# A change to a kernel

A Trainium2 kernel in raw Bass. Each change is traced through the code before it is run; then its result is given, and at the end why.

## The inputs

From the reference program:

~~~python
kernel_name = 'mk_seq_preln_d1_jaxref_r8_28c167'
~~~

The reference program's inputs, by name, type and shape:

~~~text
L0_attn_hidden_states: float32 [4, 1024, 256]
L0_attn_in_proj_w: float32 [768, 256]
L0_attn_dt_proj_w: float32 [256, 128]
L0_attn_dt_proj_b: float32 [256]
L0_attn_A_log: float32 [256, 32]
L0_attn_D_param: float32 [256]
L0_attn_out_proj_w: float32 [256, 256]
L0_attn_gate_w: float32 [704, 256]
L0_attn_up_w: float32 [704, 256]
L0_attn_down_w: float32 [256, 704]
L0_attn_norm1_w: float32 [256]
L0_attn_norm2_w: float32 [256]
L0_ffn_W1: float32 [1024, 256]
L0_ffn_W2: float32 [256, 1024]
L0_ffn_W3: float32 [1024, 256]
~~~

## The kernel

This version passes the check below. Parts that the changes do not touch are left out, as marked.

~~~python
from contextlib import ExitStack
import concourse.bass as bass
from concourse import mybir
F32 = mybir.dt.float32
F32R = mybir.dt.float32r
ALU = mybir.AluOpType
ACT = mybir.ActivationFunctionType
P = 128
D = 256
KD = D // P
SEQ = 1024
T = 512
SUB = T // P
TILES = 4 * SEQ // T
NS = 32
GH = 4
UH = 32
U = 2 * UH
FF = 704
GB = 5
H = 1024
HB = H // P
EPS = 1e-5
LAST = TILES - 1
def unit_channel(u):
    j = u % UH
    return 8 * (j % 4) + j // 4
PRE = {"uT", "dtr", "xb", "dtp0", "dtp1", "c0"}
MID = {"z", "c1"}
WIDE = 1.8
PLAN = ([("c1", 0, 2, 1.2)]
        + [("uT", k, 4, .2) for k in range(2)]
        + [("dtr", 0, 2, 1.2)]
        + [("out", k, 4, .43) for k in range(2)]
        + [("z", 0, 2, WIDE), ("xb", 0, 2, WIDE)]
        + [("hT", k, 4, .11) for k in range(2)]
        + [s for f in range(GB) for s in (("gate", f, 2, .86), ("up", f, 2, .86))] + [("gate", GB, 2, .86)]
        + [("down", k, 12, .43) for k in range(2)]
        + [("z", 1, 2, WIDE), ("c0", 0, 2, WIDE)]
        + [("xT", k, 4, .11) for k in range(2)]
        + [s for f in range(HB) for s in (("w1", f, 2, .86), ("w3", f, 2, .86))
           + ((("dtp0", 0, 1, .86),) if f == 1 else ())]
        + [("dtp1", 0, 1, .86)]
        + [("w2", k, 16, .43) for k in range(2)])
GAP = 5
AFTER = {("uT", 0): (None, 2), ("out", 0): (None, 4), ("hT", 0): (("out", 1), GAP), ("xT", 0): (("down", 1), GAP)}
RING = 3
FIRST_SLOT, LAST_SLOT = 0, 62
X_SLOT = 58
XL_SLOT = 4
SUM_COST = .9
# ... lines 52 to 56 left out
    for q, (stage, k, n, c) in enumerate(PLAN):
        if (stage, k) in AFTER:
# ... lines 59 to 69 left out
STEPS, ENDS = next(placed for placed in (place_steps(r / 100) for r in range(120, 300)) if placed)
USES = len(PLAN) + (-len(PLAN)) % RING
BANK = {step[:2]: q % RING for q, step in enumerate(PLAN)}
def build(nc, x, in_w, dt_w, dt_b, a_log, d_par, out_w, gu_w, down_w, n1, n2, w1, w3, w2, ident, pick, ysel, had, out):
    with ExitStack() as ctx:
        def sb(name, shape, dt=F32):
            return ctx.enter_context(nc.sbuf_tensor(name, shape, dt))
        def bank(name):
            return ctx.enter_context(nc.psum_tensor(name, [P, T], F32))
        def sem(name):
            return ctx.enter_context(nc.semaphore(name))
        in_s = sb("in_s", [P, KD, 6, P])
        dtw_s = sb("dtw_s", [P, 2, P])
        out_s = sb("out_s", [P, 2, D])
        gu_s = sb("gu_s", [P, KD, 2 * GB + 1, P])
        down_s = sb("down_s", [P, GB + 1, D])
        w1_s = sb("w1_s", [P, KD, H])
        w3_s = sb("w3_s", [P, KD, H])
        w2_s = sb("w2_s", [P, HB, D])
        ident_s = sb("ident_s", [P, P])
        pick_s = sb("pick_s", [P, 64 * NS], F32R)
        ysel_s = sb("ysel_s", [P, 60])
        an_s = sb("an_s", [P, U])
        par_s = sb("par_s", [P, 8])
# ... lines 94 to 104 left out
        tok = sb("tok", [P, SUB, D])
        uT_s = sb("uT_s", [P, 2, KD, T])
        kept = sb("kept", [P, 2, 2, SUB])
# ... lines 108 to 113 left out
        st_dt = sb("st_dt", [P, 2, T], F32R)
        st_dx = sb("st_dx", [P, 2, T], F32R)
        res = sb("res", [P, SUB, D])
        xo = sb("xo", [P, SUB, D])
        nT = sb("nT", [P, KD, T])
        th_s = sb("th_s", [P, 2, T])
        had_s = th_s[:, 0, 0:P]
        hd_s = sb("hd_s", [P, HB, T])
        m5_s = sb("m5_s", [P, T])
        bn = sb("bn", [P, 3, SUB, 6])
        mv = sb("mv", [P, 2, SUB, 2])
        ve = sb("ve", [P, 3, 8])
        rs = sb("rs", [P, 3, 8])
        nm = sb("nm", [P, 2, 8])
        mb = sb("mb", [P, 2, 8])
        sq = sb("sq", [P, SUB])
        p_dt = [bank(f"p_dt{k}") for k in range(2)]
        p_dx = [bank(f"p_dx{k}") for k in range(2)]
        p_y = bank("p_y")
        ring = [bank(f"p_r{k}") for k in range(RING)]
        l_w = {w: sem(f"l_{w}") for w in ("a", "b", "c", "d", "e")}
        l_x, l_xo, l_xrep, l_out = sem("l_x"), sem("l_xo"), sem("l_xrep"), sem("l_out")
        l_k = [sem(f"l_k{h}") for h in range(2)]
        l_b = [sem(f"l_b{h}") for h in range(2)]
        w_in, w_gu, w_out, w_an, w_zero, w_pick, w_had, w_w2, w_w2c = (
            sem(f"w_{n}") for n in ("in", "gu", "out", "an", "zero", "pick", "had", "w2", "w2c"))
        pe_dt, pe_dx, pe_y = sem("pe_dt"), sem("pe_dx"), sem("pe_y")
        mm = {s: sem(f"mm_{s}") for s in ("uT", "dtr", "xb", "dtp", "z", "c0", "c1", "out", "hT", "gate", "up", "down", "xT",
                                         "w1", "w3", "w2")}
        a_dA, a_u, a_uT, a_xl, a_dtr, a_xb = (sem(f"a_{n}") for n in ("dA", "u", "uT", "xl", "dtr", "xb"))
        a_c = [sem(f"a_c{h}") for h in range(2)]
        a_abs, a_rel, a_e, a_l, a_dth, a_dxh, a_zt = (sem(f"a_{n}") for n in
                                                     ("abs", "rel", "e", "l", "dth", "dxh", "zt"))
        a_sq, a_hn, a_hT, a_gt, a_xn, a_xT, a_ft = (sem(f"a_{n}") for n in
                                                          ("sq", "hn", "hT", "gt", "xn", "xT", "ft"))
        v_bt, v_sc, v_st, v_mv, v_ve, v_zs, v_w, v_ln, v_c, v_dtl, v_dxl, v_kept = (sem(f"v_{n}") for n in
                                                               ("bt", "sc", "st", "mv", "ve", "zs", "w", "ln", "c", "dtl", "dxl", "kept"))
        v_yf, v_yz, v_h, v_ms, v_ga, v_mh, v_x1, v_st2, v_mv2, v_ve2 = (
            sem(f"v_{n}") for n in ("yf", "yz", "h", "ms", "ga", "mh", "x1", "st2", "mv2", "ve2"))
        v_fa, v_hd, v_o = sem("v_fa"), sem("v_hd"), sem("v_o")
        g_rr, g_rr2, g_car = sem("g_rr"), sem("g_rr2"), sem("g_car")
        g_hc, g_r, g_r2, g_r3, g_s, g_dt, g_dx, g_hx = (sem(f"g_{n}") for n in
                                                            ("hc", "r", "r2", "r3", "s", "dt", "dx", "hx"))
        x_t = x.rearrange("b s d -> (b s) d")
        out_t = out.rearrange("b s d -> (b s) d")
        def rows(dram, t):
            return dram[bass.ds(t * T, T), :].rearrange("(s p) d -> p s d", p=P)
        def bodies(eng, body):
            body(-1, 1, True, False, False)
            body(0, 0, True, True, False)
            body(1, 1, True, True, True)
            with eng.Fori(1, LAST // 2) as pair:
                body(pair * 2, 0, True, True, True)
                body(pair * 2 + 1, 1, True, True, True)
            body(LAST - 1, 0, True, True, True)
            body(LAST, 1, False, True, True)
            body(LAST + 1, 0, False, False, True)
        def known(i):
            return isinstance(i, int)
        def from_tile(i, least):
            return not known(i) or i >= least
        block = ctx.enter_context(nc.Block())
        @block.sync
        def _(sp):
            sp.dma_start(par_s[:, 0:2], n1).then_inc(l_w["a"], 16)
            sp.dma_start(par_s[:, 2:4], n2).then_inc(l_w["a"], 16)
            sp.dma_start(par_s[:, 4:6], dt_b).then_inc(l_w["a"], 16)
            sp.dma_start(par_s[:, 6:8], d_par).then_inc(l_w["a"], 16)
            sp.dma_start(in_s[:, :, :, :], in_w).then_inc(l_w["b"], 16)
            sp.dma_start(ident_s[:, :], ident).then_inc(l_w["c"], 16)
            sp.dma_start(dtw_s[:, :, :], dt_w).then_inc(l_w["c"], 16)
            sp.dma_start(an_s[:, :], a_log).then_inc(l_w["c"], 16)
            sp.dma_start(hd_s[:, 0:4, :].rearrange("p a b -> p (a b)"), pick).then_inc(l_w["c"], 16)
            sp.dma_start(ysel_s[:, :], ysel).then_inc(l_w["c"], 16)
            sp.dma_start(tok[:, :, :], rows(x_t, 0)).then_inc(l_x, 16)
            def body(i, par, pre, units, post):
                nt = i + 1
                if known(i) and i == -1:
                    sp.dma_start(had_s, had).then_inc(l_w["d"], 16)
                    sp.wait_ge(w_pick, 1)
                    sp.dma_start(hd_s[:, 0:4, :].rearrange("p a (b d) -> p (a b) d", d=D), w2).then_inc(l_w["d"], 16)
                    sp.dma_start(out_s[:, :, :], out_w).then_inc(l_w["e"], 16)
                    sp.dma_start(gu_s[:, :, :, :], gu_w).then_inc(l_w["e"], 16)
                    sp.dma_start(down_s[:, 0:GB, :], down_w[:, 0:GB, :]).then_inc(l_w["e"], 16)
                    sp.dma_start(down_s[0:64, GB, :], down_w[0:64, GB, :]).then_inc(l_w["e"], 16)
                    sp.dma_start(w1_s[:, :, :], w1).then_inc(l_w["e"], 16)
                    sp.dma_start(w3_s[:, :, :], w3).then_inc(l_w["e"], 16)
                if post:
                    if from_tile(i - 1, 1):
                        sp.wait_ge(l_out, (i - 1) * 16)
                    sp.dma_start(xo[:, :, :], rows(x_t, i - 1)).then_inc(l_xo, 16)
                if pre:
                    sp.wait_ge(a_xb, nt + 1)
                    for h in range(2):
                        for g in range(GH):
                            sp.dma_start(xr_s[g:P:GH, 1 - par, h, :], xb_s[NS * h:NS * h + NS, :])\
                              .then_inc(l_xrep, 16)
                    for h in range(2):
                        if h == 1 and (not known(i) or nt < LAST):
                            sp.dma_start(tok[:, :, :], rows(x_t, nt + 1)).then_inc(l_x, 16)
                        if units:
                            sp.wait_ge(v_bt, i * U + UH * (h + 1))
                        for g in range(GH):
                            sp.dma_start(b_s[NS * g:NS * g + NS, h, :], xb_s[64 + NS * h:96 + NS * h, :])\
                              .then_inc(l_b[h], 16)
                        sp.wait_ge(a_dth, nt * 2 + h + 1)
                        sp.wait_ge(v_dtl, nt * 2 + h + 1)
                        sp.wait_ge(a_dxh, nt * 2 + h + 1)
                        sp.wait_ge(v_dxl, nt * 2 + h + 1)
                        if units:
                            sp.wait_ge(pe_dt, i * U + UH * (h + 1))
                        for k, st in ((kdt, st_dt), (kdx, st_dx)):
                            for part in range(2):
                                for q in range(2):
                                    sp.dma_start(k[64 * part:64 * part + 64, h, q, :].bitcast(F32),
                                                 st[64 * q:64 * q + 64, part, :].bitcast(F32)).then_inc(l_k[h], 16)
            bodies(sp, body)
            sp.wait_ge(l_out, 16 * TILES)
        @block.tensor
        def _(pe):
            freed = {"uT": (a_uT, 2), "dtr": (a_dtr, 1), "xb": (a_xb, 1), "dtp0": (a_rel, 2), "dtp1": (a_rel, 2),
                     "z": (v_zs, 2), "c0": (a_c[0], 1), "c1": (a_c[1], 1), "out": (v_h, 2), "hT": (a_hT, 2), "gate": (v_ga, GB + 1),
                     "up": (v_mh, GB + 1), "down": (v_x1, 2), "xT": (a_xT, 2), "w1": (v_fa, HB), "w3": (v_hd, HB),
                     "w2": (v_o, 2)}
            def done(stage, k, tile):
                s, per = freed[stage]
                k = {"dtp1": 1}.get(stage, k)
                if (stage, k) == ("gate", GB):
                    s = v_mh
                pe.wait_ge(s, tile * per + k + 1)
            def tile_of(stage, i):
                return i + 1 if stage in PRE else i if stage in MID else i - 1
            def bank_free(q, i, on):
# ... lines 247 to 257 left out
                if from_tile(i, 2):
                    stage = [PLAN[p] for p in uses if PLAN[p][0] not in PRE | MID][-1][0]
                    s, per = freed[stage]
                    pe.wait_ge(s, (i - 1) * per)
            def spread(i, u):
                h, p = u // UH, unit_channel(u)
# ... lines 264 to 275 left out
            def sum_states(i, m):
                pe.wait_ge(g_hc, i * U + 4 * m + 4)
                if m % 8 == 0 and (m or from_tile(i, 1)):
                    pe.wait_ge(v_yf, i * 2 + m // 8)
                for j in range(4):
                    u = 4 * m + j
                    row = unit_channel(u) % 8
                    last = nc.tensor.matmul(p_y[32 * j:32 * j + 32, :], ysel_s[:, 28 - 4 * row:60 - 4 * row],
                                            h_s[:, u % 8, :], start=(m % 8 == 0), stop=(m % 8 == 7))
                last.then_inc(pe_y, 1)
            def dense(q, j, i, par, on):
# ... lines 287 to 296 left out
                elif stage in ("dtr", "xb", "c0", "c1", "z"):
                    blk = {"dtr": 0, "xb": 1, "c0": 2, "c1": 3, "z": 4}[stage] + k
                    pe.wait_ge(a_uT, t * 2 + j + 1)
                    u_par = 1 - par if stage in PRE else par
                    ins = nc.tensor.matmul(ps[:, :], in_s[:, j, blk, :], uT_s[:, u_par, j, :],
                                           start=(j == 0), stop=(j == 1))
                elif stage in ("dtp0", "dtp1"):
                    pe.wait_ge(a_dtr, t + 1)
                    ins = nc.tensor.matmul(ps[:, :], dtw_s[:, int(stage[3]), :], dtr_s[:, :], start=True, stop=True)
                elif stage == "out":
                    s, c = 2 * k + j // 2, j % 2
                    if j == 0:
                        pe.wait_ge(v_yz, t * 2 + 2)
                    ins = nc.tensor.matmul(ps[:, D * (j // 2):D * (j // 2) + D], zs_s[:, c, P * s:P * s + P],
                                           out_s[:, c, :], start=(c == 0), stop=(c == 1))
                elif stage in ("gate", "up"):
                    blk = 2 * k + (stage == "up")
                    pe.wait_ge(a_hT, t * 2 + j + 1)
                    ins = nc.tensor.matmul(ps[:, :], gu_s[:, j, blk, :], nT[:, j, :], start=(j == 0), stop=(j == 1))
                elif stage == "down":
                    s, f = 2 * k + j // 6, j % 6
                    if k == 0:
                        pe.wait_ge(v_mh, t * 6 + f + 1)
                    src = m5_s[:, P * s:P * s + P] if f == GB else hd_s[:, f, P * s:P * s + P]
                    ins = nc.tensor.matmul(ps[:, D * (j // 6):D * (j // 6) + D], src, down_s[:, f, :],
                                           start=(f == 0), stop=(f == GB))
                elif stage in ("w1", "w3"):
                    w = w1_s if stage == "w1" else w3_s
                    pe.wait_ge(a_xT, t * 2 + j + 1)
                    ins = nc.tensor.matmul(ps[:, :], w[:, j, P * k:P * k + P], nT[:, j, :],
                                           start=(j == 0), stop=(j == 1))
                else:
                    s, f = 2 * k + j // 8, j % 8
                    if k == 0:
                        pe.wait_ge(v_hd, t * 8 + f + 1)
                    ins = nc.tensor.matmul(ps[:, D * (j // 8):D * (j // 8) + D], hd_s[:, f, P * s:P * s + P],
                                           w2_s[:, f, :], start=(f == 0), stop=(f == HB - 1))
                if j == n - 1:
                    ins.then_inc(mm[stage[:3] if stage[:3] == "dtp" else stage], 1)
            def transform_w2():
                pe.wait_ge(w_had, 6)
                pe.wait_ge(a_c[0], 1)
                pe.wait_ge(a_rel, 2)
                for k in range(4):
                    ps = ring[k] if k < RING else p_y
                    nc.tensor.matmul(ps[:, :], had_s, hd_s[:, 4 + k, :], start=True, stop=True).then_inc(w_w2, 1)
            def body(i, par, pre, units, post):
                def on(stage):
                    return pre if stage in PRE else units if stage in MID else post
                for u in range(U):
                    if known(i) and i == -1 and u == ENDS["dtp1", 0] + 1:
                        transform_w2()
                    if known(i) and i == 0 and u == 0:
                        pe.wait_ge(w_w2c, 4)
                        pe.wait_ge(w_out, 2)
                        pe.wait_ge(w_gu, 2)
                        pe.wait_ge(w_zero, 4)
                    if (units if u + 2 < U else pre):
                        spread(i + (u + 2) // U, (u + 2) % U)
# ... lines 356 to 359 left out
                    for q, j in STEPS.get(u, []):
                        if on(PLAN[q][0]):
                            dense(q, j, i, par, on)
            pe.wait_ge(w_pick, 1)
            pe.wait_ge(w_in, 2)
            pe.wait_ge(l_w["c"], 80)
            bodies(pe, body)
        @block.scalar
        def _(act):
            A = nc.scalar.activation
            act.wait_ge(l_w["a"], 64)
            act.wait_ge(l_w["b"], 16)
            for k in range(KD):
                A(in_s[:, k, :, :], in_s[:, k, :, :], ACT.Copy, scale=par_s[:, k:k + 1]).then_inc(w_in, 1)
            act.wait_ge(l_w["c"], 80)
            A(an_s[:, :], an_s[:, :], ACT.Exp).then_inc(w_an, 1)
            act.wait_ge(w_an, 1)
            A(an_s[:, :], an_s[:, :], ACT.Copy, scale=-1.0).then_inc(w_an, 1)
            act.wait_ge(w_an, 2)
            def scale_weights():
                act.wait_ge(l_w["e"], 96)
                act.wait_ge(w_zero, 4)
                A(out_s[:, :, :], out_s[:, :, :], ACT.Copy, scale=0.5).then_inc(w_out, 1)
                A(down_s[:, :, :], down_s[:, :, :], ACT.Copy, scale=0.5).then_inc(w_out, 1)
                for k in range(KD):
                    A(gu_s[:, k, :, :], gu_s[:, k, :, :], ACT.Copy, scale=par_s[:, 2 + k:3 + k]).then_inc(w_gu, 1)
            def keep_w2():
                for k in range(4):
                    act.wait_ge(w_w2, k + 1)
                    src = (ring[k] if k < RING else p_y)[:, :].rearrange("p (b d) -> p b d", d=D)
                    A(w2_s[:, 2 * k:2 * k + 2, :], src, ACT.Copy).then_inc(w_w2c, 1)
            def decay(i, u):
                act.wait_ge(pe_dt, i * U + u + 1)
                c = UH * (u // UH) + unit_channel(u)
                A(p_dt[u % 2][:, :], p_dt[u % 2][:, :], ACT.Exp, scale=an_s[:, c:c + 1]).then_inc(a_dA, 1)
            def normalise(dst, src, scale, bias, signal):
                for s in range(SUB):
                    if bias is None:
                        ins = A(dst[:, s, :], src[:, s, :], ACT.Copy, scale=scale[:, s:s + 1])
                    else:
                        ins = A(dst[:, s, :], src[:, s, :], ACT.Identity, scale=scale[:, s:s + 1],
                                bias=bias[:, s:s + 1])
                ins.then_inc(signal, 1)
            def softplus(t, u, h):
                s0 = ENDS[f"dtp{h}", 0]
                m = t * 2 + h
                if u == s0 + 1:
                    act.wait_ge(mm["dtp"], m + 1)
                    if h or from_tile(t, 1):
                        act.wait_ge(v_c, m)
                        act.wait_ge(g_dt, m)
                        if h == 0:
                            act.wait_ge(v_yz, m - 1)
                    v = ring[BANK[f"dtp{h}", 0]][:, :]
                    A(sp_e[:, :], v, ACT.Abs, bias=par_s[:, 4 + h:5 + h]).then_inc(a_abs, 1)
                    A(sp_r[:, :], v, ACT.Relu, bias=par_s[:, 4 + h:5 + h]).then_inc(a_rel, 1)
                    act.wait_ge(a_abs, m + 1)
                    A(sp_e[:, :], sp_e[:, :], ACT.Exp, scale=-1.0).then_inc(a_e, 1)
                if u == s0 + 3:
                    act.wait_ge(v_w, m + 1)
                    if h or from_tile(t, 1):
                        act.wait_ge(v_dtl, m)
                    A(sp_l[:, :], sp_w[:, :], ACT.Ln).then_inc(a_l, 1)
                if u == s0 + 8:
                    if h:
                        act.wait_ge(l_k[0], (t + 1) * 128)
                    elif from_tile(t, 1):
                        act.wait_ge(l_k[1], t * 128)
                    act.wait_ge(g_dt, m + 1)
                    A(st_dt[:, 0, :], sp_l[:, :], ACT.Copy).then_inc(a_dth, 1)
                    act.wait_ge(g_dx, m + 1)
                    A(st_dx[:, 0, :], sp_w[:, :], ACT.Copy).then_inc(a_dxh, 1)
            def body(i, par, pre, units, post):
                nt, pt, other = i + 1, i - 1, 1 - par
                for u in range(U):
                    if known(i) and i == -1 and u == ENDS["dtp0", 0] + 5:
                        scale_weights()
                    if known(i) and i == -1 and u == ENDS["dtp1", 0] + 5:
                        keep_w2()
                    if (units if u + 1 < U else pre):
                        decay(i + (u + 1) // U, (u + 1) % U)
                    if units:
                        for k in range(2):
                            if u == ENDS["z", k] + 1:
                                act.wait_ge(mm["z"], i * 2 + k + 1)
                                if from_tile(i, 1):
                                    act.wait_ge(mm["out"], i * 2)
                                A(zs_s[:, k, :], ring[BANK["z", k]][:, :], ACT.Tanh, scale=0.5).then_inc(a_zt, 1)
                        if u == ENDS["c1", 0] + 1:
                            act.wait_ge(mm["c1"], i + 1)
                            if from_tile(i, 1):
                                act.wait_ge(g_hc, i * U)
                            A(c_s[:, 1, :], ring[BANK["c1", 0]][:, :], ACT.Copy).then_inc(a_c[1], 1)
                    if pre:
                        if u == 0:
                            act.wait_ge(g_r, nt + 1)
                            normalise(tok, tok, rs[:, 0, SUB:], mb[:, 0, SUB:], a_u)
                        for k in range(2):
                            if u == ENDS["uT", k] + 1:
                                act.wait_ge(mm["uT"], nt * 2 + k + 1)
                                if from_tile(i, 1):
                                    act.wait_ge(mm["z"], i * 2)
                                A(uT_s[:, other, k, :], ring[BANK["uT", k]][:, :], ACT.Copy).then_inc(a_uT, 1)
                        if u == ENDS["c0", 0] + 1:
                            act.wait_ge(mm["c0"], nt + 1)
# ... lines 465 to 481 left out
                    if post:
                        if u == XL_SLOT:
                            act.wait_ge(l_xo, (pt + 1) * 16)
                            act.wait_ge(v_kept, pt + 1)
                            if from_tile(pt, 1):
                                act.wait_ge(a_xn, pt)
                                act.wait_ge(v_o, pt * 2)
                            normalise(res, xo, kept[:, other, 0, :], kept[:, other, 1, :], a_xl)
                        for k in range(2):
                            if u == ENDS["out", k] + 1:
                                act.wait_ge(v_h, pt * 2 + k + 1)
                                if k == 0 and from_tile(pt, 1):
                                    act.wait_ge(v_hd, pt * HB)
                                for s in (2 * k, 2 * k + 1):
                                    ins = A(th_s[:, s // 2, D * (s % 2):D * (s % 2) + D], res[:, s, :], ACT.Square,
                                            accum_out=sq[:, s:s + 1])
                                ins.then_inc(a_sq, 1)
                    if post:
                        if u == ENDS["out", 1] + 3:
                            act.wait_ge(g_r2, pt + 1)
                            if pre:
                                act.wait_ge(mm["uT"], nt * 2 + 2)
                            normalise(tok, res, rs[:, 1, :], None, a_hn)
                        for k in range(2):
                            if u == ENDS["hT", k] + 1:
                                act.wait_ge(mm["hT"], pt * 2 + k + 1)
                                if from_tile(pt, 1):
                                    act.wait_ge(mm["w3"], pt * HB)
                                A(nT[:, k, :], ring[BANK["hT", k]][:, :], ACT.Copy).then_inc(a_hT, 1)
                            if u == ENDS["xT", k] + 1:
                                act.wait_ge(mm["xT"], pt * 2 + k + 1)
                                act.wait_ge(mm["gate"], (pt + 1) * (GB + 1))
                                A(nT[:, k, :], ring[BANK["xT", k]][:, :], ACT.Copy).then_inc(a_xT, 1)
                        for f in range(GB + 1):
                            if u == ENDS["gate", f] + 1:
                                act.wait_ge(mm["gate"], pt * (GB + 1) + f + 1)
                                if f >= 2:
                                    act.wait_ge(v_mh, pt * (GB + 1) + f - 1)
                                elif from_tile(pt, 1):
                                    act.wait_ge(v_hd, pt * HB)
                                n = 64 if f == GB else P
                                A(th_s[0:n, f % 2, :], ring[BANK["gate", f]][0:n, :], ACT.Tanh, scale=0.5)\
                                    .then_inc(a_gt, 1)
                        if u == ENDS["down", 1] + 2:
                            act.wait_ge(g_r3, pt + 1)
                            act.wait_ge(mm["hT"], pt * 2 + 2)
                            normalise(tok, res, rs[:, 2, :], mb[:, 1, :], a_xn)
                        for f in range(HB):
                            if u == ENDS["w1", f] + 1:
                                act.wait_ge(mm["w1"], pt * HB + f + 1)
                                if f >= 2:
                                    act.wait_ge(v_hd, pt * HB + f - 1)
                                else:
                                    act.wait_ge(v_mh, (pt + 1) * (GB + 1))
                                A(th_s[:, f % 2, :], ring[BANK["w1", f]][:, :], ACT.Tanh, scale=0.5)\
                                    .then_inc(a_ft, 1)
            bodies(act, body)
        @block.vector
        def _(dve):
            V = nc.vector
# ... lines 542 to 548 left out
            def butterflies():
                dve.wait_ge(l_w["d"], 32)
                for n, d in enumerate((4, 2, 1)):
                    if n:
                        dve.wait_ge(w_had, 2 * n)
                    a, b = (0, 4) if n % 2 == 0 else (4, 0)
                    src, dst = (hd_s[:, o:o + 4, :].rearrange("p a (b c) -> p (a b c)", c=D)
                                .rearrange("p (o two e) -> p o two e", two=2, e=d * D) for o in (a, b))
                    V.tensor_tensor(dst[:, :, 0, :], src[:, :, 0, :], src[:, :, 1, :], ALU.add).then_inc(w_had, 1)
                    V.tensor_tensor(dst[:, :, 1, :], src[:, :, 0, :], src[:, :, 1, :], ALU.subtract)\
                        .then_inc(w_had, 1)
            def drive(i, u):
                h = u // UH
                n = i * U + u
                if u % UH == 0:
                    dve.wait_ge(l_b[h], (i + 1) * 64)
                dve.wait_ge(pe_dx, n + 1)
                if u >= 4 or from_tile(i, 1):
                    dve.wait_ge(v_sc, n - 3)
                V.tensor_tensor(bt_s[:, u % 4, :], p_dx[u % 2][:, :], b_s[:, h, :], ALU.mult)\
                    .then_inc(v_bt, 1)
            def scan(i, par, u):
                n = i * U + u
                dve.wait_ge(a_dA, n + 1)
                dve.wait_ge(v_bt, n + 1)
                if u >= 8 or from_tile(i, 1):
                    dve.wait_ge(pe_y, i * (U // 4) + u // 4 - 1)
                if par:
                    dve.wait_ge(g_car, (i - 1) * (U // 2) + u + 1)
                V.tensor_tensor_scan(h_s[:, u % 8, :], p_dt[u % 2][:, :], bt_s[:, u % 4, :],
                                     carry[:, u:u + 1] if par else 0.0, ALU.mult, ALU.add).then_inc(v_sc, 1)
            def gate_y(t, par, h):
                m = t * 2 + h
                dve.wait_ge(pe_y, t * (U // 4) + 8 * h + 8)
                dve.wait_ge(g_dt, min(t + 1 + h, TILES) * 2 if known(t) else (t + 1 + h) * 2)
                V.scalar_tensor_tensor(out=sp_r[:, :], in0=xr_s[:, par, h, :], scalar=par_s[:, 6 + h:7 + h],
                                       in1=p_y[:, :], op0=ALU.mult, op1=ALU.add).then_inc(v_yf, 1)
            def gate_z(t, par, h):
                dve.wait_ge(v_yf, t * 2 + h + 1)
                dve.wait_ge(v_zs, t * 2 + h + 1)
                V.tensor_tensor(zs_s[:, h, :], sp_r[:, :], zs_s[:, h, :], ALU.mult).then_inc(v_yz, 1)
            def x_stats(t, s):
                if s == 0:
                    dve.wait_ge(l_x, (t + 1) * 16)
                if from_tile(t, 1):
                    dve.wait_ge(v_ve, t)
                for k in (s, s + 1):
                    V.bn_stats(bn[:, 0, k, :], tok[:, k, :]).then_inc(v_st, 1)
            def x_moments(t):
                dve.wait_ge(v_st, t * 4 + 4)
                V.tensor_copy(nm[:, 1, 4:5], half_s[:, 0:1])
                for s in range(SUB):
                    V.bn_aggr(mv[:, 0, s, :], bn[:, 0, s, :]).then_inc(v_mv, 1)
                dve.wait_ge(v_mv, t * 4 + 4)
                if from_tile(t, 1):
                    dve.wait_ge(g_r, t)
                V.tensor_scalar(ve[:, 0, 0:SUB], mv[:, 0, :, 1], EPS, None, ALU.add)
                V.tensor_scalar(ve[:, 0, SUB:], mv[:, 0, :, 1], 1.0 + EPS, EPS * EPS, ALU.mult, ALU.add)
                V.tensor_scalar(nm[:, 0, 0:SUB], mv[:, 0, :, 0], -1.0, None, ALU.mult)
                V.tensor_scalar(nm[:, 0, SUB:], mv[:, 0, :, 0], -1.0, None, ALU.mult).then_inc(v_ve, 1)
            def body(i, par, pre, units, post):
                nt, pt, other = i + 1, i - 1, 1 - par
                for u in range(U):
                    if known(i) and i == -1 and u == ENDS["dtr", 0]:
                        butterflies()
                    if pre and (not known(i) or nt < LAST):
                        if u in (X_SLOT, X_SLOT + 1):
                            x_stats(nt + 1, 2 * (u - X_SLOT))
                        if u == X_SLOT + 2:
                            x_moments(nt + 1)
                    if (units if u + 1 < U else pre):
                        drive(i + (u + 1) // U, (u + 1) % U)
# ... lines 621 to 625 left out
                    if units:
                        for k in range(2):
                            if u == ENDS["z", k] + 2:
                                dve.wait_ge(a_zt, i * 2 + k + 1)
                                V.scalar_tensor_tensor(out=zs_s[:, k, :], in0=zs_s[:, k, :], scalar=1.0,
                                                       in1=ring[BANK["z", k]][:, :], op0=ALU.add, op1=ALU.mult)\
                                    .then_inc(v_zs, 1)
                    if pre:
                        if u == XL_SLOT + 1:
# ... lines 635 to 669 left out
                    if post:
                        for k in range(2):
                            two = slice(2 * k, 2 * k + 2)
                            def view(stage):
                                return ring[BANK[stage, k]][:, :].rearrange("p (s d) -> p s d", d=D)
                            if u == ENDS["out", k] + 1:
                                dve.wait_ge(mm["out"], pt * 2 + k + 1)
                                dve.wait_ge(a_xl, pt + 1)
                                V.tensor_tensor(res[:, two, :], view("out"), res[:, two, :], ALU.add)\
                                    .then_inc(v_h, 1)
                            if u == ENDS["down", k] + 1:
                                dve.wait_ge(mm["down"], pt * 2 + k + 1)
                                dve.wait_ge(g_hx, pt * 2 + k + 1)
                                V.tensor_tensor(res[:, two, :], view("down"), res[:, two, :], ALU.add)\
                                    .then_inc(v_x1, 1)
                                dve.wait_ge(v_x1, pt * 2 + k + 1)
                                for s in (2 * k, 2 * k + 1):
                                    V.bn_stats(bn[:, 1, s, :], res[:, s, :]).then_inc(v_st2, 1)
                                if k == 1:
                                    dve.wait_ge(v_st2, pt * 4 + 4)
                                    V.tensor_copy(nm[:, 1, 5:6], half_s[:, 0:1])
                                    for s in range(SUB):
                                        V.bn_aggr(mv[:, 1, s, :], bn[:, 1, s, :]).then_inc(v_mv2, 1)
                            if u == min(ENDS["w2", k] + 2, U - 1):
                                dve.wait_ge(mm["w2"], pt * 2 + k + 1)
                                dve.wait_ge(g_hx, pt * 2 + 2)
                                V.tensor_tensor(xo[:, two, :], view("w2"), res[:, two, :], ALU.add)\
                                    .then_inc(v_o, 1)
                        if u == ENDS["out", 1] + 2:
                            dve.wait_ge(a_sq, pt * 2 + 2)
# ... lines 700 to 703 left out
                        if u == ENDS["down", 1] + 1:
# ... lines 705 to 707 left out
                            V.tensor_scalar(ve[:, 2, 0:SUB], mv[:, 1, :, 1], EPS, None, ALU.add)
                            V.tensor_scalar(nm[:, 1, 0:SUB], mv[:, 1, :, 0], -1.0, None, ALU.mult).then_inc(v_ve2, 1)
                        for f in range(GB + 1):
                            m = pt * (GB + 1) + f
# ... lines 712 to 738 left out
                                V.tensor_tensor(hd_s[:, f, :], th_s[:, f % 2, :], ring[BANK["w3", f]][:, :],
                                                ALU.mult).then_inc(v_hd, 1)
# ... lines 741 to 745 left out
        def _(pool):
            G = nc.gpsimd
            pool.wait_ge(w_zero, 4)
            def x_norm(t):
                pool.wait_ge(v_ve, t + 1)
                if from_tile(t, 1):
                    pool.wait_ge(v_kept, t)
                    pool.wait_ge(a_u, t)
                G.tensor_tensor(rs[:, 0, :], ve[:, 0, :], half_s[:, :], ALU.pow).then_inc(g_rr, 1)
                pool.wait_ge(g_rr, t + 1)
                G.tensor_tensor(mb[:, 0, :], nm[:, 0, :], rs[:, 0, :], ALU.mult).then_inc(g_r, 1)
# ... lines 757 to 815 left out
def kernel(**inputs):
# ... lines 817 to 819 left out
    def arr(name):
        return np.asarray(inputs["L0_" + name])
    def blocks(w, cols):
        return w.reshape(-1, P, cols).transpose(1, 0, 2)
# ... lines 824 to 826 left out
    gate, up = arr("attn_gate_w").T, arr("attn_up_w").T
    gu = np.concatenate([w[:, f * P:min(f * P + P, FF)] for f in range(GB + 1) for w in (gate, up)], axis=1)
    down = np.zeros(((GB + 1) * P, D), np.float32)
# ... lines 830 to 856 left out
    for name, a in data.items():
        arrays[f"in_{name}"] = np.ascontiguousarray(a)
        args[name] = nc.dram_tensor(f"in_{name}", a.shape, F32, kind="ExternalInput").ap()
    args["out"] = nc.dram_tensor("out_0", (4, SEQ, D), F32, kind="ExternalOutput").ap()
# ... lines 861 to 864 left out
~~~

## The check

Each version is built for the chip and then run in the instruction-level simulator with its race detector on. The run must end, and the outputs must be finite and agree with the reference within bounds. A version can fail by a data race, a semaphore race, a deadlock, NaN or inf, wrong values, a read of memory that it has not written, or a refusal by the build. The simulator fills memory that was never written with NaN and refuses most reads of bytes that still belong to an earlier tile. The race detector takes semaphore waits and drains, with what follows from them, as order. Queue order serves between TensorE's matmuls and transposes, except in the row-tile case below; on another engine it does not order a compute instruction's write after an earlier compute instruction's read, whatever the distance. It also counts as data races, when nothing orders them, two engines on one PSUM bank and 32-partition quadrant, reads included; two matmuls from different row tiles of one tiling mode into one bank and quadrant; and two Pool instructions in which different Q7 cores both read or both write the same 16 partitions, the cores being counted from each operand's start partition. A wait on an engine's compute instruction covers its earlier compute instructions. Most reads of SBUF or PSUM bytes last written under another tensor's name are refused, padding included.

## Change 1, to the kernel above

~~~diff
--- before.py
+++ after.py
@@ -34,12 +34,12 @@
         + [("out", k, 4, .43) for k in range(2)]
         + [("z", 0, 2, WIDE), ("xb", 0, 2, WIDE)]
         + [("hT", k, 4, .11) for k in range(2)]
-        + [s for f in range(GB) for s in (("gate", f, 2, .86), ("up", f, 2, .86))] + [("gate", GB, 2, .86)]
+        + [s for f in range(GB) for s in (("gate", f, 2, .86), ("up", f, 2, .86))
+           + ((("dtp0", 0, 1, .86),) if f == 3 else ())] + [("gate", GB, 2, .86)]
         + [("down", k, 12, .43) for k in range(2)]
         + [("z", 1, 2, WIDE), ("c0", 0, 2, WIDE)]
         + [("xT", k, 4, .11) for k in range(2)]
-        + [s for f in range(HB) for s in (("w1", f, 2, .86), ("w3", f, 2, .86))
-           + ((("dtp0", 0, 1, .86),) if f == 1 else ())]
+        + [s for f in range(HB) for s in (("w1", f, 6, .216), ("w3", f, 6, .216))]
         + [("dtp1", 0, 1, .86)]
         + [("w2", k, 16, .43) for k in range(2)])
 GAP = 5
@@ -83,8 +83,10 @@
         out_s = sb("out_s", [P, 2, D])
         gu_s = sb("gu_s", [P, KD, 2 * GB + 1, P])
         down_s = sb("down_s", [P, GB + 1, D])
-        w1_s = sb("w1_s", [P, KD, H])
-        w3_s = sb("w3_s", [P, KD, H])
+        w1h_s = sb("w1h_s", [P, KD, H], F32R)
+        w3h_s = sb("w3h_s", [P, KD, H], F32R)
+        w1l_s = sb("w1l_s", [P, KD, H], F32R)
+        w3l_s = sb("w3l_s", [P, KD, H], F32R)
         w2_s = sb("w2_s", [P, HB, D])
         ident_s = sb("ident_s", [P, P])
         pick_s = sb("pick_s", [P, 64 * NS], F32R)
@@ -119,6 +121,7 @@
         th_s = sb("th_s", [P, 2, T])
         had_s = th_s[:, 0, 0:P]
         hd_s = sb("hd_s", [P, HB, T])
+        w13 = [hd_s[:, o:o + 4, :].rearrange("p a b -> p (a b)").rearrange("p (k h) -> p k h", k=KD) for o in (0, 4)]
         m5_s = sb("m5_s", [P, T])
         bn = sb("bn", [P, 3, SUB, 6])
         mv = sb("mv", [P, 2, SUB, 2])
@@ -131,12 +134,12 @@
         p_dx = [bank(f"p_dx{k}") for k in range(2)]
         p_y = bank("p_y")
         ring = [bank(f"p_r{k}") for k in range(RING)]
-        l_w = {w: sem(f"l_{w}") for w in ("a", "b", "c", "d", "e")}
+        l_w = {w: sem(f"l_{w}") for w in ("a", "b", "c", "d", "e", "f")}
         l_x, l_xo, l_xrep, l_out = sem("l_x"), sem("l_xo"), sem("l_xrep"), sem("l_out")
         l_k = [sem(f"l_k{h}") for h in range(2)]
         l_b = [sem(f"l_b{h}") for h in range(2)]
-        w_in, w_gu, w_out, w_an, w_zero, w_pick, w_had, w_w2, w_w2c = (
-            sem(f"w_{n}") for n in ("in", "gu", "out", "an", "zero", "pick", "had", "w2", "w2c"))
+        w_in, w_gu, w_out, w_an, w_zero, w_pick, w_had, w_w2, w_w2c, w_hi, w_lo = (
+            sem(f"w_{n}") for n in ("in", "gu", "out", "an", "zero", "pick", "had", "w2", "w2c", "hi", "lo"))
         pe_dt, pe_dx, pe_y = sem("pe_dt"), sem("pe_dx"), sem("pe_y")
         mm = {s: sem(f"mm_{s}") for s in ("uT", "dtr", "xb", "dtp", "z", "c0", "c1", "out", "hT", "gate", "up", "down", "xT",
                                          "w1", "w3", "w2")}
@@ -146,8 +149,8 @@
                                                      ("abs", "rel", "e", "l", "dth", "dxh", "zt"))
         a_sq, a_hn, a_hT, a_gt, a_xn, a_xT, a_ft = (sem(f"a_{n}") for n in
                                                           ("sq", "hn", "hT", "gt", "xn", "xT", "ft"))
-        v_bt, v_sc, v_st, v_mv, v_ve, v_zs, v_w, v_ln, v_c, v_dtl, v_dxl, v_kept = (sem(f"v_{n}") for n in
-                                                               ("bt", "sc", "st", "mv", "ve", "zs", "w", "ln", "c", "dtl", "dxl", "kept"))
+        v_bt, v_sc, v_st, v_mv, v_ve, v_zs, v_w, v_ln, v_c, v_dtl, v_dxl, v_kept, v_xTl = (sem(f"v_{n}") for n in
+                                                               ("bt", "sc", "st", "mv", "ve", "zs", "w", "ln", "c", "dtl", "dxl", "kept", "xTl"))
         v_yf, v_yz, v_h, v_ms, v_ga, v_mh, v_x1, v_st2, v_mv2, v_ve2 = (
             sem(f"v_{n}") for n in ("yf", "yz", "h", "ms", "ga", "mh", "x1", "st2", "mv2", "ve2"))
         v_fa, v_hd, v_o = sem("v_fa"), sem("v_hd"), sem("v_o")
@@ -196,8 +199,10 @@
                     sp.dma_start(gu_s[:, :, :, :], gu_w).then_inc(l_w["e"], 16)
                     sp.dma_start(down_s[:, 0:GB, :], down_w[:, 0:GB, :]).then_inc(l_w["e"], 16)
                     sp.dma_start(down_s[0:64, GB, :], down_w[0:64, GB, :]).then_inc(l_w["e"], 16)
-                    sp.dma_start(w1_s[:, :, :], w1).then_inc(l_w["e"], 16)
-                    sp.dma_start(w3_s[:, :, :], w3).then_inc(l_w["e"], 16)
+                if known(i) and i == 0:
+                    sp.wait_ge(w_w2, 4)
+                    sp.dma_start(w13[0], w1).then_inc(l_w["f"], 16)
+                    sp.dma_start(w13[1], w3).then_inc(l_w["f"], 16)
                 if post:
                     if from_tile(i - 1, 1):
                         sp.wait_ge(l_out, (i - 1) * 16)
@@ -233,7 +238,7 @@
         def _(pe):
             freed = {"uT": (a_uT, 2), "dtr": (a_dtr, 1), "xb": (a_xb, 1), "dtp0": (a_rel, 2), "dtp1": (a_rel, 2),
                      "z": (v_zs, 2), "c0": (a_c[0], 1), "c1": (a_c[1], 1), "out": (v_h, 2), "hT": (a_hT, 2), "gate": (v_ga, GB + 1),
-                     "up": (v_mh, GB + 1), "down": (v_x1, 2), "xT": (a_xT, 2), "w1": (v_fa, HB), "w3": (v_hd, HB),
+                     "up": (v_mh, GB + 1), "down": (v_x1, 2), "xT": (v_xTl, 2), "w1": (v_fa, HB), "w3": (v_hd, HB),
                      "w2": (v_o, 2)}
             def done(stage, k, tile):
                 s, per = freed[stage]
@@ -321,10 +326,14 @@
                     ins = nc.tensor.matmul(ps[:, D * (j // 6):D * (j // 6) + D], src, down_s[:, f, :],
                                            start=(f == 0), stop=(f == GB))
                 elif stage in ("w1", "w3"):
-                    w = w1_s if stage == "w1" else w3_s
-                    pe.wait_ge(a_xT, t * 2 + j + 1)
-                    ins = nc.tensor.matmul(ps[:, :], w[:, j, P * k:P * k + P], nT[:, j, :],
-                                           start=(j == 0), stop=(j == 1))
+                    hi, lo = (w1h_s, w1l_s) if stage == "w1" else (w3h_s, w3l_s)
+                    kd, w, x_low = ((0, hi, 0), (0, lo, 0), (1, hi, 0), (1, lo, 0), (0, hi, 1), (1, hi, 1))[j]
+                    if x_low:
+                        pe.wait_ge(v_xTl, t * 2 + kd + 1)
+                    else:
+                        pe.wait_ge(a_xT, t * 2 + kd + 1)
+                    part = st_dx[:, kd, :] if x_low else st_dt[:, kd, :]
+                    ins = nc.tensor.matmul(ps[:, :], w[:, kd, P * k:P * k + P], part, start=(j == 0), stop=(j == 5))
                 else:
                     s, f = 2 * k + j // 8, j % 8
                     if k == 0:
@@ -346,6 +355,8 @@
                 for u in range(U):
                     if known(i) and i == -1 and u == ENDS["dtp1", 0] + 1:
                         transform_w2()
+                    if known(i) and i == 1 and u == 0:
+                        pe.wait_ge(w_lo, 2)
                     if known(i) and i == 0 and u == 0:
                         pe.wait_ge(w_w2c, 4)
                         pe.wait_ge(w_out, 2)
@@ -377,7 +388,7 @@
             A(an_s[:, :], an_s[:, :], ACT.Copy, scale=-1.0).then_inc(w_an, 1)
             act.wait_ge(w_an, 2)
             def scale_weights():
-                act.wait_ge(l_w["e"], 96)
+                act.wait_ge(l_w["e"], 64)
                 act.wait_ge(w_zero, 4)
                 A(out_s[:, :, :], out_s[:, :, :], ACT.Copy, scale=0.5).then_inc(w_out, 1)
                 A(down_s[:, :, :], down_s[:, :, :], ACT.Copy, scale=0.5).then_inc(w_out, 1)
@@ -408,8 +419,8 @@
                     if h or from_tile(t, 1):
                         act.wait_ge(v_c, m)
                         act.wait_ge(g_dt, m)
-                        if h == 0:
-                            act.wait_ge(v_yz, m - 1)
+                    if h and from_tile(t, 1) or from_tile(t, 2):
+                        act.wait_ge(v_yz, m - 2)
                     v = ring[BANK[f"dtp{h}", 0]][:, :]
                     A(sp_e[:, :], v, ACT.Abs, bias=par_s[:, 4 + h:5 + h]).then_inc(a_abs, 1)
                     A(sp_r[:, :], v, ACT.Relu, bias=par_s[:, 4 + h:5 + h]).then_inc(a_rel, 1)
@@ -421,6 +432,8 @@
                         act.wait_ge(v_dtl, m)
                     A(sp_l[:, :], sp_w[:, :], ACT.Ln).then_inc(a_l, 1)
                 if u == s0 + 8:
+                    if h and from_tile(t, 2):
+                        act.wait_ge(mm["w3"], (t - 1) * HB)
                     if h:
                         act.wait_ge(l_k[0], (t + 1) * 128)
                     elif from_tile(t, 1):
@@ -436,6 +449,9 @@
                         scale_weights()
                     if known(i) and i == -1 and u == ENDS["dtp1", 0] + 5:
                         keep_w2()
+                    if known(i) and i == 0 and u in (10, 14):
+                        act.wait_ge(l_w["f"], 32)
+                        A((w1h_s if u == 10 else w3h_s)[:, :, :], w13[0 if u == 10 else 1], ACT.Copy).then_inc(w_hi, 1)
                     if (units if u + 1 < U else pre):
                         decay(i + (u + 1) // U, (u + 1) % U)
                     if units:
@@ -506,12 +522,15 @@
                             if u == ENDS["hT", k] + 1:
                                 act.wait_ge(mm["hT"], pt * 2 + k + 1)
                                 if from_tile(pt, 1):
-                                    act.wait_ge(mm["w3"], pt * HB)
+                                    act.wait_ge(mm["gate"], pt * (GB + 1))
                                 A(nT[:, k, :], ring[BANK["hT", k]][:, :], ACT.Copy).then_inc(a_hT, 1)
                             if u == ENDS["xT", k] + 1:
                                 act.wait_ge(mm["xT"], pt * 2 + k + 1)
-                                act.wait_ge(mm["gate"], (pt + 1) * (GB + 1))
-                                A(nT[:, k, :], ring[BANK["xT", k]][:, :], ACT.Copy).then_inc(a_xT, 1)
+                                if pre:
+                                    act.wait_ge(l_k[0], (nt + 1) * 128)
+                                else:
+                                    act.wait_ge(l_k[1], TILES * 128)
+                                A(st_dt[:, k, :], ring[BANK["xT", k]][:, :], ACT.Copy).then_inc(a_xT, 1)
                         for f in range(GB + 1):
                             if u == ENDS["gate", f] + 1:
                                 act.wait_ge(mm["gate"], pt * (GB + 1) + f + 1)
@@ -580,7 +599,7 @@
             def gate_y(t, par, h):
                 m = t * 2 + h
                 dve.wait_ge(pe_y, t * (U // 4) + 8 * h + 8)
-                dve.wait_ge(g_dt, min(t + 1 + h, TILES) * 2 if known(t) else (t + 1 + h) * 2)
+                dve.wait_ge(g_dt, min(m + 3, TILES * 2) if known(t) else m + 3)
                 V.scalar_tensor_tensor(out=sp_r[:, :], in0=xr_s[:, par, h, :], scalar=par_s[:, 6 + h:7 + h],
                                        in1=p_y[:, :], op0=ALU.mult, op1=ALU.add).then_inc(v_yf, 1)
             def gate_z(t, par, h):
@@ -611,6 +630,11 @@
                 for u in range(U):
                     if known(i) and i == -1 and u == ENDS["dtr", 0]:
                         butterflies()
+                    if known(i) and i == 0 and u in (12, 16):
+                        dve.wait_ge(w_hi, 1 if u == 12 else 2)
+                        hi, w = (w1h_s, w1l_s) if u == 12 else (w3h_s, w3l_s)
+                        V.tensor_tensor(w[:, :, :], w13[0 if u == 12 else 1], hi[:, :, :].bitcast(F32), ALU.subtract)\
+                            .then_inc(w_lo, 1)
                     if pre and (not known(i) or nt < LAST):
                         if u in (X_SLOT, X_SLOT + 1):
                             x_stats(nt + 1, 2 * (u - X_SLOT))
@@ -690,6 +714,11 @@
                                     V.tensor_copy(nm[:, 1, 5:6], half_s[:, 0:1])
                                     for s in range(SUB):
                                         V.bn_aggr(mv[:, 1, s, :], bn[:, 1, s, :]).then_inc(v_mv2, 1)
+                            if u == ENDS["xT", k] + 1:
+                                dve.wait_ge(a_xT, pt * 2 + k + 1)
+                                V.tensor_tensor(st_dx[:, k, :], ring[BANK["xT", k]][:, :],
+                                                st_dt[:, k, :].bitcast(F32), ALU.subtract)\
+                                    .then_inc(v_xTl, 1)
                             if u == min(ENDS["w2", k] + 2, U - 1):
                                 dve.wait_ge(mm["w2"], pt * 2 + k + 1)
                                 dve.wait_ge(g_hx, pt * 2 + 2)
~~~

### Trace

1. Hunks in order.
- PLAN: `dtp0` moves from after `w1`/`w3` f==1 to after gate/up f==3; `w1`/`w3` take 6 steps instead of 2.
- SBUF: `w1_s`, `w3_s` become four F32R tensors; `w13` views `hd_s` as two halves.
- Semaphores: `l_w["f"]`, `w_hi`, `w_lo`, `v_xTl` are new.
- SP: `w1`/`w3` load into `w13` at i==0.
- PE: `xT` is freed by `v_xTl`; `w1`/`w3` read `st_dt`/`st_dx`; PE waits `w_lo` at i==1.
- ACT: `l_w["e"]` 96 becomes 64; new `v_yz` wait; `mm["w3"]` wait before staging; hi copies; the `hT` wait; `xT` goes to `st_dt`.
- DVE: `gate_y`'s `g_dt` count; lo subtracts; the `xT` low part into `st_dx`.

2. PLAN and banks. The length is 47 before and after, so USES stays 48. The new indices are `dtp0` 18, gate4 19, `down` 22 and 23, `xT` 26 and 27, `w1`/`w3` 28 to 43, `dtp1` 44, `w2` 45 and 46. Banks are q % 3: `dtp0` 0, `dtp1` 2, `xT` 2 and 0. place_steps and bank_free are partly left out, so exact slots cannot be stated. `BANK` is computed from PLAN, so readers follow it.

3. Weight load. `w13[0]` covers 4*512 = 2048 words per partition, viewed as 2 x 1024, the shape of the old `w1_s`. SP waits `w_w2` 4; `transform_w2` gives four increments after waiting `w_had` 6. So the butterflies' reads of blocks 0:4 and PE's reads of 4:8 are finished before the DMA writes. ACT waits `l_w["f"]` 32, both loads. The `e` group is now out, gu, down, down: 64. These counts close.

4. Does anything overwrite `hd_s` before the lo subtract has read it? DVE reads `w13` at i=0, u=12 and 16, and ACT at 10 and 14. `hd_s` is next written by post stages, first at i=1. PE waits `w_lo` 2 at i=1, u=0, so gate/up products of tile 0 come after it; the `hd_s` write needs such a product. `w_lo` itself comes after `w_hi`. F32R reads by DVE are bitcast to F32. All four split weights are written before `w1` of tile 0. That closes.

5. Matmul terms. j = 0..5 selects (0,hi,hi), (0,lo,hi), (1,hi,hi), (1,lo,hi), (0,hi,lo), (1,hi,lo). Start is j==0 and stop j==5. Both operands are F32R. The dropped lo*lo term is tiny, so values are plausible.

6. Sharing `st_dt` and `st_dx`. In body i with pre, `xT` waits `l_k[0]` at (nt+1)*128. Each h issues 2*2*2 = 8 DMAs of 16, which is 128, so the h=0 staging has been read. DVE's `st_dx` write waits `a_xT`, hence the same. The h=1 staging waits `mm["w3"]` at (t-1)*HB; with t = i+1 and pt = t-2 that is the whole of tile pt. PE had waited `v_xTl`, so DVE's read of `st_dt` is covered too. At i = LAST+1 no staging intervenes, but `mm["xT"]` covers the earlier PE `w3` reads. That closes.

7. `sp_r`. For `gate_y(t,·,0)`, m+3 = 2t+3 is `dtp0` of tile t+1; for h=1, 2t+4 is its `dtp1`. ACT's Relu for t=i+1, h=1 waits `v_yz` 2i+1, and h=0 waits 2i. These match. `hT` overwriting `nT` waits `mm["gate"]` pt*6, the last gate, which follows the ups in PE order. That closes.

8. Which other order rested on `dtp0` coming late? SP's body has, at the start of h==1, `sp.dma_start(tok[:, :, :], rows(x_t, nt + 1)).then_inc(l_x, 16)` with no wait directly before it. The waits preceding it in this body are `a_xb` nt+1, `v_bt` i*U+32, `a_dth`, `v_dtl`, `a_dxh`, `v_dxl` at nt*2+1, and `pe_dt` i*U+32.
`tok` has other users: in body i, ACT runs `normalise(tok, res, rs[:, 2, :], mb[:, 1, :], a_xn)` at u == ENDS["down",1]+2, for the `xT` stage. The new `x` rows must therefore land after that normalise and after its consumer.

9. Before the change, `dtp0` was planned after `w3` f==1, past `xT`. ACT's staging, at ENDS["dtp0"]+8, then came after the `xT` evacuation, which had waited `mm["xT"]`. So `a_dth` nt*2+1 covered both `a_xn` and the transposes. That was the only link from SP to these users.

10. After the change, is staging still behind `a_xn`? Between `dtp0` and the end of `down` k=1 lie gate4, up4, gate5 at 1.72 each and 24 steps of .43, about 15.5 in cost. The whole plan costs about 91.5 over 63 slots, and `SUM_COST` presumably adds to this, so a slot holds about 1.5 of dense work. `down` k=1 thus ends about 10 slots after `dtp0`, and `a_xn` is about 12 after; staging is 8 after. The `xT` transposes start a further GAP of 5 after `down`, about 15 after `dtp0`. So `a_dth` and `a_dxh` are issued on ACT before `a_xn`, not after.

11. Could another of SP's waits carry the order? `v_bt` i*U+32 is `drive(i,31)` at u=30, and `pe_dt` i*U+32 is a spread at u=29; `xT` ends near slot 38 or later. `v_dtl` and `v_dxl` are DVE low parts whose lines are left out; they depend on the staging, and SP's copies after them must finish before `xT` is evacuated (`l_k[0]`, step 6). If their DVE slot sat after a wait on the `xT` evacuation, that would itself close a cycle with `l_k[0]`. So SP's h=0 waits cannot imply the completed evacuation. From the other side, ACT's `a_xn` waits only `g_r3` and `mm["hT"]`; the printed `l_x` wait is DVE's, in `x_stats` at slot 58. Nothing printed makes the `tok` DMA follow `a_xn` or the transposes. The Trainium skill's DMA page gives the completion semaphore as the order an author has, and none here covers this write.

12. First place: i=1, the first body with pre and post together, nt=2. The load of tile 3 into `tok` is issued around slot 31 to 33, with ACT's `a_xn` write of `tok` a few slots later and its transposes after that. The DMA write and the ACT write are unordered; wrong values would follow too.

13. Deadlock question: `xT` waits `l_k[0]` of nt, which needs `drive(i,31)` at slot 30 and staging at about slot 31. The estimate puts `xT` near 38, so SP can proceed. The SBUF total cannot be formed; the growth is 16 KiB per partition.

14. Weighing: the new weight split, the `st_dt` sharing and the `sp_r` counts hold. The unguarded `tok` reload lost its implied order when `dtp0` moved ahead of `xT`. The forecast is a data race on `tok`, ranked above the unsummed space and a deadlock through unseen slots.

Verdict before the run: it fails with a data race (chance of passing: 8 in 100).

### Result

The version failed with a data race.

~~~text
RaceCondition: Single-core race (core 0)
WRITE(tok) without proper synchronization with prior op WRITE(tok) that updates l_x to 64, but this WRITE only waited on l_x >= 48. The prior op is SDMA packets on HWDGE queue of SP (qSPDynamicHW) engines 0,1,2,3,4,5,6,7,8,9,10,11,12,13,14,15 (#106 on engine 0).
Prior Instruction I-189 :  SP DMACopy out=[dt.float32@tok_set:[[1024, 128], [256, 4], [1, 256]]] in=[dt.float32@in_x_set+393216:[[256, 128], [32768, 4], [1, 256]]] queue=qSPDynamicHW mode=Copy oob_is_err=True cce_op=AluOpType.bypass single_packet=False ant_dge_precooked=True  update:S[l_x]+=16
Current Instruction I-5884 : ACT Activation wait:S[mm_hT]>=2 out=[dt.float32@tok_set:[[1024, 128], [1, 256]]] in=[dt.float32@res_set:[[1024, 128], [1, 256]], dt.float32@mb_set+8:[[16, 128], [1, 1]], dt.float32@rs_set+16:[[24, 128], [1, 1]], 0] func=ActivationFunctionType.Identity 
~~~

## Trying a fix

Steps 8 to 12 found it. The load of tile 3, which takes l_x to 64, is the prior write; I-5884, the tile 0 normalise behind mm_hT >= 2, knows only 48. SP needs mm["xT"] at i*2, covering that normalise and the transposes reading tok.

~~~diff
--- before.py
+++ after.py
@@ -216,4 +216,6 @@
                     for h in range(2):
                         if h == 1 and (not known(i) or nt < LAST):
+                            if post:
+                                sp.wait_ge(mm["xT"], i * 2)
                             sp.dma_start(tok[:, :, :], rows(x_t, nt + 1)).then_inc(l_x, 16)
                         if units:
~~~

Tile i-1 brings mm["xT"] to i*2, so both the a_xn writes and the last transposes precede the reload. The h=0 copies feeding l_k[0] are issued before the new wait, and no printed xT dependency needs the h=1 copies, so a deadlock looks unlikely. x_stats still waits for l_x at slot 58. The remaining risk is a second race or a wait in left-out lines that also relied on the late dtp0; this weighs less than the closed fault. Chance of passing: 77 in 100.

The patched version passed the check.

The pass confirms that SP's wait on `mm["xT"]` orders the `tok` reload for the check; the patched version was not run on a chip. It cures the fault. That the count covers the `a_xn` writes rests on PE's left-out wait, which the tries do not flag. The reload can no longer overlap the transposes, and SP's h=1 copies queue behind the same wait. No other printed place shows the slip. The try's "no printed xT dependency needs the h=1 copies" is too wide: in the bodies without `pre`, ACT waits `l_k[1]` at `TILES * 128` before it copies `xT` out. Those copies are issued by body `LAST - 1` at the latest, where the reload and its new wait are absent, so that wait closes no cycle.

## Why change 1 failed

The message gives the rule: a write to `tok` must be ordered against the DMA that writes it. In the passing kernel the load had no wait of its own either. `dtp0` came after `xT` in PLAN, so ACT's h=0 staging (`a_dth`, `a_dxh`), which SP awaits first, followed the `xT` evacuation and its `mm["xT"]` wait. The Trainium skill's overview also says that engines synchronize only through semaphores, so a chip can be harmed: rows landing early would be overwritten before the next tile uses them (not run).

The trace in hindsight. The forecast was right. Steps 8 to 12 decided it.

Step 8, "The waits preceding it in this body are", omits `sp.wait_ge(l_out, (i - 1) * 16)`, present from i=2; it covers output only up to tile i−2 and does not help.

Step 9, "the only link from SP to these users", is false: SP also awaited `a_dxh`, raised by the same staging after the `xT` evacuation.

The slot estimates in steps 10, 12 and 13 rest on the left-out `place_steps`; step 11 infers around the left-out `v_dtl` and `v_dxl` lines. The result settles the missing order on `tok`, not the exact slots; the patched version's pass settles the deadlock and space doubts of steps 13 and 14 for the check.

To carry over. When a stage is moved earlier in a software-pipelined plan, list every wait on that stage's semaphores and ask which other buffer's reuse was ordered only because the stage used to come late, here the `tok` reload.
